# A change to a kernel

A Trainium2 kernel in raw Bass. Each change is traced through the code before it is run; then its result is given, and at the end why.

## The inputs

From the reference program:

~~~python
kernel_name = 'mk_metaformer_d1_conv_nhwc256_391ef7'
~~~

The reference program's inputs, by name, type and shape:

~~~text
x: float32 [4, 64, 64, 256]
L0_ffn_W_gat: float32 [256, 16]
L0_ffn_att_src: float32 [4, 4]
L0_ffn_att_dst: float32 [4, 4]
L0_ffn_b_gat: float32 [16]
L0_ffn_ln_gamma: float32 [16]
L0_ffn_ln_beta: float32 [16]
L0_ffn_W1: float32 [4, 256, 512]
L0_ffn_b1: float32 [4, 512]
L0_ffn_W2: float32 [4, 512, 256]
L0_ffn_b2: float32 [4, 256]
L0_ffn_edge_index: int32 [2, 1048576]
~~~

## The kernel

This version passes the check below. Parts that the changes do not touch are left out, as marked.

~~~python
import numpy as np
import concourse.bass as bass
from concourse import mybir
F32 = mybir.dt.float32
BF16 = mybir.dt.bfloat16
I32 = mybir.dt.int32
ALU = mybir.AluOpType
ACT = mybir.ActivationFunctionType
AX = mybir.AxisListType
P = 128
IMAGES, SIDE, D = 4, 64, 256
M = SIDE * SIDE
TOKENS = IMAGES * M
TILES = TOKENS // P
PAIRS = TILES // 2
PAIRS_OF_IMAGE = M // P // 2
DC = D // P
BANK = 512
CORR_CHUNKS = M // BANK
EXPERTS, HEADS, HID = 4, 4, 512
HC = HID // P
GAT = HEADS * EXPERTS
TAB = HEADS + GAT + HEADS
# ... lines 24 to 27 left out
EQ = 4
# ... lines 29 to 34 left out
MASKED = -1.0e30
SUPER = P
GROUPS = SUPER // 4
SCAT = 128
SCAT_SEMS = 8
SUM_SLOTS = 4
# ... lines 41 to 61 stand in the diff
          ((0, 1), (2, 4), (3, 8), (5, 6), (7, 12), (9, 10), (11, 13), (14, 15)),
          ((1, 3), (2, 5), (4, 8), (6, 9), (7, 11), (10, 13), (12, 14)),
          ((1, 2), (3, 5), (4, 11), (6, 8), (7, 9), (10, 12), (13, 14)),
          ((2, 3), (4, 5), (6, 7), (8, 9), (10, 11), (12, 13)),
# ... lines 66 to 114 left out
    for how, layer, block in plan:
# ... lines 116 to 138 left out
        before = layer
    return out, before, inside
LAYERS = [[(side + a, side + z) for side in (0, WIRES) for a, z in layer] for layer in layers()]
UP_TO_32 = len(LAYERS) - 7
SORT_PLAN = ([("corr", LAYERS[0], by_64)] + [("tile", x, by_64) for x in LAYERS[1:UP_TO_32]]
             + [("swapped", LAYERS[UP_TO_32], by_bit0)] + [("tile", x, by_bit0) for x in LAYERS[UP_TO_32 + 1:-2]])
LAST_PLAN = [("tile", LAYERS[-2], by_bit0), ("swapped", LAYERS[-1], no_block)]
MERGE_PLAN = ([("full", LAYERS[-2], by_bit3), ("tile", LAYERS[-1], by_bit3),
# ... lines 147 to 156 left out
NET_COLS = NET_AT[-1]
def ticks_of_round(plan, first):
    wires = len(SORT_PLAN)
# ... lines 160 to 173 stand in the diff
    r = np.arange(P)
    c[:, C_IDENT:C_IDENT + P] = np.eye(P)
    c[:, C_RANK:C_RANK + P] = (r[:, None] < r[None, :]) + BIG * np.eye(P)
    c[:, C_ONES:C_ONES + P] = 1.0
# ... lines 178 to 199 left out
STAGES = sort_stages()
N_STAGES = len(STAGES)
SPARSE = 4
N_FULL = N_STAGES - SPARSE
MERGES = sorted({p for p, _ in STAGES})
N_CARRIED = 2 * len(MERGES)
FIRST_MERGE = sum(p == WIRES for p, _ in STAGES)
# ... lines 207 to 212 left out
def first_of(p):
    return STAGES.index((p, p))
def edges_of(buf, p, which):
    w, at, apart = ((p // 4, 1, 5), (p // 8, 0, 15))[which]
    return buf.rearrange("p (n m w) -> p n m w", m=2 * p // w, w=w)[:, :, at::apart, :]
# ... lines 218 to 223 left out
    at = set(positions)
# ... lines 225 to 238 left out
        first = min(lo - n * apart for n, (_, lo, _) in enumerate(runs))
# ... lines 240 to 250 left out
        for step in range(1, STEP):
# ... lines 252 to 277 left out
TOP = 1 << (SPARSE - 1)
assert all(RANKS.index(q) == q // STEP for q in RANKS) and KEPT[1] == {M - 1} and KEPT[2] <= KEPT[TOP]
BROUGHT = {8: sorted(KEPT[8]), 4: sorted(KEPT[4] - KEPT[2]), 2: []}
class Tally:
    def __init__(self, engine, sem, base=0):
        self.engine, self.sem, self.base, self.n = engine, sem, base, 0
# ... lines 284 to 286 left out
    def wait(self):
        self.engine.wait_ge(self.sem, self.base + self.n)
# ... lines 289 to 293 left out
def build(nc, x, w_gat, att_src, att_dst, b_gat, ln_gamma, ln_beta, w1, b1, w2, b2, edges, consts, out):
    sb = nc.alloc_sbuf_tensor
    sem = nc.alloc_semaphore
    def scratch(name, shape, dt=F32):
        return nc.dram_tensor(name, shape, dt, kind="Internal").ap()
    settled = [sem(f"settled_{e}") for e in ("vector", "gpsimd", "sync", "tensor", "scalar")]
    xnt_d = scratch("xnt_d", [P, DC, TOKENS])
    hk_d = scratch("hk_d", [P, DC, TOKENS])
# ... lines 302 to 312 left out
    arena = sb("arena", [P, 10 * M], F32)
    xnt = arena[:, 6 * M:8 * M].rearrange("p (c m) -> p c m", c=DC)
    w1s = arena[:, 8 * M:9 * M].rearrange("p (e c f) -> p e c f", e=EXPERTS, c=DC)
    w2s = arena[:, 9 * M:10 * M].rearrange("p (e m f) -> p e m f", e=EXPERTS, m=HC)
# ... lines 317 to 323 stand in the diff
    ones_bf = sb("ones_bf", [P, P], BF16)
    iota_bf = sb("iota_bf", [P, 2, P], BF16)
    many = sb("many", [P, TILES], F32)
    last_row = sb("last_row", [P, TAB], F32)
# ... lines 328 to 330 left out
    psum = nc.alloc_psum_tensor("psum", [P, 8, BANK], F32)
# ... lines 332 to 334 left out
    def carve(first, shape, dt=F32):
# ... lines 336 to 346 left out
    b.arena, b.att_dst, b.att_src, b.b1, b.b1s, b.b2 = (
        arena, att_dst, att_src, b1, b1s, b2)
    b.b2s, b.b_gat, b.carve, b.chunk_tile_d, b.consts, b.counts = (
        b2s, b_gat, carve, chunk_tile_d, consts, counts)
    b.cst, b.edges, b.eps, b.gat, b.gathered_d, b.ident = (
        cst, edges, eps, gat, gathered_d, ident)
    b.iota, b.iota_bf, b.ln_beta, b.ln_gamma, b.loops_d, b.ones = (
        iota, iota_bf, ln_beta, ln_gamma, loops_d, ones)
    b.ones_bf, b.order_bf, b.out_t, b.place_d, b.psum, b.rank_bf = (
        ones_bf, order_bf, out_t, place_d, psum, rank_bf)
    b.sb, b.sem, b.settled, b.sorted_d, b.table_d, b.w1 = (
        sb, sem, settled, sorted_d, table_d, w1)
    b.w1s, b.w2, b.w2s, b.w_gat, b.words_d, b.wtab = (
        w1s, w2, w2s, w_gat, words_d, wtab)
    b.x2_d, b.x_t, b.xnt, b.xnt_d, b.y_d = (
        x2_d, x_t, xnt, xnt_d, y_d)
    b.hk_d, b.net, b.many, b.last_row = hk_d, net, many, last_row
# ... lines 364 to 370 left out
def prepare(nc, b):
    sem, carve, psum = b.sem, b.carve, b.psum
    const_in, weight_in = sem("const_in"), sem("weight_in")
# ... lines 374 to 381 left out
    stats_ready, std_ready, normed, turned, turned_copied = (
        sem("stats_ready"), sem("std_ready"), sem("normed"), sem("turned"), sem("turned_copied"))
# ... lines 384 to 386 left out
    at = 0
# ... lines 388 to 414 left out
    N_E = ECOLS // ECHUNK // 2
    SUBS = ECHUNK // 64
    N_X = TILES // 8
# ... lines 418 to 424 stand in the diff
                sp.dma_start(b.gat[:, n, :], v.rearrange("(o k) -> o k", o=1).broadcast_to([P, GAT])).then_inc(
                    const_in, 16)
            sp.dma_start(b.wtab[:, :, HEADS:HEADS + GAT], b.w_gat.rearrange("(c p) n -> p c n", p=P)).then_inc(
                const_in, 16)
# ... lines 429 to 434 left out
            for e in range(EXPERTS):
                with nc.allow_non_contiguous_dma("biases by hidden unit"):
                    sp.dma_start(b.b1s[:, e, :], b.b1[e].rearrange("(m p) -> p m", p=P)).then_inc(weight_in, 16)
            sp.dma_start(b.b2s[:], b.b2[:, :]).then_inc(weight_in, 16)
            for s in range(2):
                sp.dma_start(xs[s], x_q[s]).then_inc(x_in[s], 16)
            with sp.Fori(0, N_X) as i:
                for s in range(2):
# ... lines 443 to 445 left out
                    sp.dma_start(b.hk_d[:, :, bass.ds(tok, 512)], ht[s]).then_inc(xt_out[s], 16)
                    nxt = ((i * 2 + s + 2) % (TILES // 4))
                    sp.dma_start(xs[s], x_q[bass.ds(nxt, 1)].rearrange("o p q d -> (o p) q d")).then_inc(x_in[s], 16)
            sp.wait_ge(fill_out, 64)
            sp.wait_ge(weight_in, 16 * (EXPERTS + 1))
# ... lines 451 to 580 left out
def rank(nc, b):
    sem, carve, psum = b.sem, b.carve, b.psum
    RING = 4 * RING_GROUPS
    PAIR_OF_HOTS = 2 * SUPER * P
    flat = b.arena[:].bitcast(BF16)
# ... lines 586 to 588 left out
    at = PAIR_OF_HOTS // 2 + RING * P
# ... lines 590 to 607 left out
    carry = carve(at + 2760, [2, P])
# ... lines 609 to 618 left out
    before = carve(0, [CHUNK_COLS, P])
# ... lines 620 to 632 left out
        here, there = slot * SUPER * P + j * P, PAIR_OF_HOTS + (j - 1) % RING * P
        return flat[:, here:here + 2 * (there - here)].rearrange("p (two c) -> p two c", two=2)[:, :, 0:P]
    with nc.Block() as block:
# ... lines 636 to 786 left out
        def _(act):
# ... lines 788 to 802 left out
            with act.Fori(0, SUPERS // 2) as i:
                for s in range(2):
# ... lines 805 to 807 left out
                    nc.scalar.activation(count_bf, psum[:, 4, 0:P], ACT.Copy).then_inc(count_copied, 1)
                    act.wait_ge(carry_sum_ready, k + 1)
                    nc.scalar.activation(carry[0:1, 1 - s, :], psum[0:1, 7, 0:P], ACT.Copy).then_inc(carry_ready, 1)
                    steps_of(k + 1, 1 - s)
        @block.sync
        def _(sp):
# ... lines 814 to 824 left out
def pool_rows(nc, b):
    sem, carve, psum, sb = b.sem, b.carve, b.psum, b.sb
    keys = [b.arena[:, 2 * n * M:2 * (n + 1) * M] for n in range(2)]
    fresh = b.arena[:, 4 * M:6 * M]
    fresh_low = fresh[:, 2 * (M - LO):].rearrange("p (g m) -> p g m", g=2)
# ... lines 830 to 836 stand in the diff
    tt = sb("tt", [P, DC, 2 * P], F32)
    tab = sb("tab", [P, 2, TAB], F32)
    hid = sb("hid", [P, HC, 2 * P], F32)
    ys = sb("ys", [P, 2, D], F32)
# ... lines 841 to 848 left out
    hk_in, rows_in, weight_in = sem("hk_in"), sem("rows_in"), sem("ffn_weight_in")
    fe_ready = [sem(f"fe_ready{s}") for s in range(SLOTS)]
    fe_copied = [sem(f"fe_copied{s}") for s in range(SLOTS)]
    sorted_, carried = sem("sorted"), sem("carried")
    tailed = sem("tailed")
    resid_in, x2_ready, x2_out = sem("resid_in"), sem("x2_ready"), sem("x2_out")
    std_ready, tn_ready, tn_turned, tt_ready = sem("std2_ready"), sem("tn_ready"), sem("tn_turned"), sem("tt_ready")
    tab_ready, tab_copied, tab_out = sem("tab_ready"), sem("tab_copied"), sem("tab_out")
    hid_ready, gelu_ready, y_ready, y_copied = sem("hid_ready"), sem("gelu_ready"), sem("y_ready"), sem("y_copied")
    y_out = sem("y_out")
# ... lines 859 to 861 left out
    x_p = b.x_t.rearrange("(i g) p d -> i p g d", g=2)
    x2_p = b.x2_d.rearrange("(i g) p d -> i p g d", g=2)
    y_p = b.y_d.rearrange("(i g) p (e d) -> i p e g d", g=2, e=EXPERTS)
# ... lines 865 to 902 stand in the diff
            for e in range(EXPERTS):
# ... lines 904 to 996 stand in the diff
            def down(i, e, n):
# ... lines 998 to 1005 stand in the diff
                if first:
# ... lines 1007 to 1048 stand in the diff
                dve.wait_ge(tailed, (i + 1) * SPARSE)
                dve.wait_ge(resid_in, (i + 1) * 16)
                t = Tally(dve, dve_step, base=i * STEPS)
                t.then(nc.vector.tensor_tensor(x2[:], x2[:], pooled[:], ALU.add))
# ... lines 1053 to 1061 left out
            def normalise(i):
# ... lines 1063 to 1068 left out
                last.then_inc(tn_ready, 1)
# ... lines 1070 to 1083 left out
            def sparse(i, s, k, after_first):
                source, target = both[(s - 1) % 2], both[s % 2]
                if s == N_FULL:
                    dve.wait_ge(sorted_, (i + 1) * 2 * N_FULL)
                    dve.wait_ge(carried, (i + 1) * N_CARRIED)
                else:
                    dve.wait_ge(tailed, i * SPARSE + (s - N_FULL))
                if k == 1 and after_first:
                    dve.wait_ge(tn_turned, i)
                for ops, other, op in zip(RANK_OPS if k == 1 else SPARSE_OPS[k], (k, -k), (ALU.max, ALU.min)):
                    for runs in ops:
                        to = pooled[:, :, runs[2]:runs[2] + runs[5]] if k == 1 else covered(target, runs, 0, True)
                        last = nc.vector.tensor_tensor(to, covered(source, runs, 0, k < TOP),
                                                       covered(source, runs, other, k < TOP), op)
                for q in [M - 1] if k == 1 else BROUGHT[k]:
                    at, to = place(q) if k < TOP else q, place(q)
# ... lines 1100 to 1102 left out
            def compare(source, target, p, k):
                hi_in, lo_in = compared(source, p, k)
                hi_out, lo_out = compared(target, p, k)
                nc.vector.tensor_tensor(hi_out, hi_in, lo_in, ALU.max)
                return nc.vector.tensor_tensor(lo_out, hi_in, lo_in, ALU.min)
# ... lines 1108 to 1111 left out
            def bring_together(source, target, g):
                for n in range(0, M // 1024, 2):
                    hi_in, lo_in = block_of(source, n, g), block_of(source, n + 1, g)
                    at = g * M + n * 1024
# ... lines 1116 to 1122 stand in the diff
                        sparse(i, s, k, after_first)
                        continue
                    source, target = keys[(s - 1) % 2], keys[s % 2]
                    whole = edge if s < FIRST_MERGE else 2 * M
# ... lines 1127 to 1134 stand in the diff
                            across = (p, k) in ((1024, 1024), (1024, 512)) or s == FIRST_MERGE
                            dve.wait_ge(sorted_, (i * N_FULL + s) * 2 + (0 if across else h - 1))
                            if h == 0 and k in (p // 4, p // 16):
# ... lines 1138 to 1191 stand in the diff
            def turn(i):
# ... lines 1193 to 1272 stand in the diff
                        pool.wait_ge(scattered[k], i * (2 * per_sem * 16) + (s * per_sem * 16 if s else 0))
                    pool.sem_inc(b.settled[1], 1)
                    col = (i * 2 + s) * SCAT
# ... lines 1276 to 1292 left out
def segment_max(nc, b):
    sem, carve, psum = b.sem, b.carve, b.psum
    N = SUM_SLOTS
    R = range(N)
    MOST = (MAX_CHUNKS + N) // N
    table = carve(0, [TILES, TAB])
    top = carve(TILES * TAB, [TILES, HEADS])
    at = TILES * (TAB + HEADS)
# ... lines 1301 to 1304 left out
    source = [carve(at + 16 * s + 4, [EQ], I32) for s in R]
# ... lines 1306 to 1323 left out
    spread_ready, turned = of_slots("spread_ready"), of_slots("turned")
# ... lines 1325 to 1431 left out
    sem, carve, psum = b.sem, b.carve, b.psum
    W = HEADS + GAT
    table = carve(0, [TILES, TAB])
    top = carve(TILES * TAB, [TILES, HEADS])
    at = TILES * (TAB + HEADS)
# ... lines 1437 to 1462 left out
    info_step, low_ready, hot_ready, turned, copied, looked_up, z_step, exp_ready, value_ready, summed, added = (
        sem_("info_step"), sem_("low_ready"), sem_("hot_ready"), sem_("turned"), sem_("copied"), sem_("looked_up"),
        sem_("z_step"), sem_("exp_ready"), sem_("value_ready"), sem_("summed"), sem_("added"))
# ... lines 1466 to 1592 left out
    sem, carve, psum = b.sem, b.carve, b.psum
    W = HEADS + GAT
    table = carve(0, [TILES, TAB])
    at = TILES * (TAB + HEADS)
# ... lines 1597 to 1610 left out
    place = carve(at + 6784, [TILES, EXPERTS])
# ... lines 1612 to 1614 left out
    step, own_ready, own_exp, var_ready, std_ready, less_ready, gate_exp = (
        sem("route_step"), sem("own_ready"), sem("own_exp"), sem("route_var_ready"), sem("route_std_ready"),
        sem("less_ready"), sem("gate_exp"))
# ... lines 1618 to 1679 left out
    Q, SLOTS = 2, 3
# ... lines 1681 to 1688 left out
    ROUNDS = TILES // Q
# ... lines 1690 to 1757 left out
~~~

## The check

Each version is built for the chip and then run in the instruction-level simulator with its race detector on. The run must end, and the outputs must be finite and agree with the reference within bounds. A version can fail by a data race, a semaphore race, a deadlock, NaN or inf, wrong values, a read of memory that it has not written, or a refusal by the build. The simulator fills memory that was never written with NaN and refuses most reads of bytes that still belong to an earlier tile.

## Change 1, to the kernel above

~~~diff
--- before.py
+++ after.py
@@ -41,21 +41,23 @@
 RING_GROUPS, LAG = 4, 2
 HI_AT = 7 * M + M // 2
 LOW_AT = HI_AT + (ECOLS + SUPER) // 2
-C_IDENT, C_RANK, C_ONES, C_IOTA = 0, P, 2 * P, 3 * P
-C_DIAG = 5 * P
+C_IDENT, C_IOTA = 0, P
+C_LIFT = C_IOTA + 2 * P
+C_MEET = C_LIFT + 1
+C_KEPT = C_MEET + 1
+C_RANK, C_ONES = C_KEPT, C_KEPT + P
+C_DIAG = C_ONES + P
 C_FOLD = C_DIAG + 64
 C_CID = C_FOLD + 16
 C_WINDOW = C_CID + CHUNK_COLS
 C_BEFORE = C_WINDOW + 2 * P - 1
 C_PICK = C_BEFORE + 3 * GROUPS
-C_LIFT = C_PICK + GROUPS
-C_MEET = C_LIFT + 1
-C_ALL = C_MEET + 1
+C_ALL = C_PICK + GROUPS
 C_NET = C_ALL
 WIRES = P
 HALF = WIRES // 2
 UNIT_GROUPS = 4
-SLOTS = 2
+SLOTS = 3
 SORT16 = (((0, 5), (1, 4), (2, 12), (3, 13), (6, 7), (8, 9), (10, 15), (11, 14)),
           ((0, 2), (1, 10), (3, 6), (4, 7), (5, 14), (8, 11), (9, 12), (13, 15)),
           ((0, 8), (1, 3), (2, 11), (4, 13), (5, 9), (6, 10), (7, 15), (12, 14)),
@@ -160,14 +162,49 @@
     at = [NET_AT[n] for n in list(range(wires)) + list(range(first, first + len(plan)))]
     out = [(how, a, layer == halving(2 * WIRES, WIRES)) for (how, layer, _), a in zip(SORT_PLAN + plan, at)]
     return out + [("wires", NET_AT[wires], False)]
-MERGED_ROUNDS = 1
-LO = MERGED_ROUNDS * SLOTS * UNIT_GROUPS * WIRES
-ROUNDS = M // WIRES // UNIT_GROUPS // SLOTS
-FRONT = [ticks_of_round(MERGE_PLAN, len(SORT_PLAN) + 1 + len(LAST_PLAN)) if j < MERGED_ROUNDS else
-         ticks_of_round(LAST_PLAN, len(SORT_PLAN) + 1) for j in range(ROUNDS)]
-TICK_OF = [(j, t) for j in range(ROUNDS) for t in range(len(FRONT[j]))]
-PER_PAIR = len(TICK_OF)
-LAST_FIRST = PER_PAIR - len(FRONT[-1]) + 1
+UNITS = M // WIRES // UNIT_GROUPS
+UNIT_KEYS = UNIT_GROUPS * WIRES
+MERGED_UNITS = 4
+PLAIN_UNITS = UNITS - MERGED_UNITS
+LO = MERGED_UNITS * UNIT_KEYS
+BODY_PAIRS = SLOTS
+PLAIN_TICKS = ticks_of_round(LAST_PLAN, len(SORT_PLAN) + 1)
+MERGED_TICKS = ticks_of_round(MERGE_PLAN, len(SORT_PLAN) + 1 + len(LAST_PLAN))
+BEHIND = 10
+class Stream:
+    def __init__(self, slot):
+        self.entries, self.after_corr, self.after_pair, self.first_wires = [], [], [], []
+        for r in range(BODY_PAIRS):
+            corr = None
+            for u in range(UNITS):
+                if (r * UNITS + u) % SLOTS == slot:
+                    ticks = PLAIN_TICKS if u < PLAIN_UNITS else MERGED_TICKS
+                    corr = len(self.entries) + 1
+                    self.entries += [(r, u, t) for t in range(len(ticks))]
+            self.after_corr.append(corr)
+            self.after_pair.append(len(self.entries))
+def ticks_of_unit(u):
+    return PLAIN_TICKS if u < PLAIN_UNITS else MERGED_TICKS
+STREAMS = [Stream(s) for s in range(SLOTS)]
+BODY = len(STREAMS[0].entries)
+assert all(len(x.entries) == BODY for x in STREAMS)
+def half_tick(h):
+    x, s = divmod(h, SLOTS)
+    n = x - s * BEHIND
+    return s, -(n // BODY), n % BODY
+def found(r, u, t):
+    for h in range(SLOTS * (BODY + SLOTS * BEHIND)):
+        s, n = h % SLOTS, h // SLOTS - h % SLOTS * BEHIND
+        if n >= 0 and STREAMS[s].entries[n % BODY] == (r, u, t):
+            return h
+FIRST_WIRES = [found(r, 0, len(PLAIN_TICKS) - 1) for r in range(BODY_PAIRS)]
+LAST_WIRES = [max(found(r, u, len(ticks_of_unit(u)) - 1) for u in range(UNITS)) for r in range(BODY_PAIRS)]
+LAST_CORR = [max(found(r, u, 0) for u in range(UNITS)) for r in range(BODY_PAIRS)]
+NEXT_CORR = [min(found((r + 1) % BODY_PAIRS, u, 0) for u in range(UNITS)) + (r == BODY_PAIRS - 1) * SLOTS * BODY
+             for r in range(BODY_PAIRS)]
+for r in range(BODY_PAIRS):
+    assert LAST_WIRES[r] < FIRST_WIRES[(r + 1) % BODY_PAIRS] + (r == BODY_PAIRS - 1) * SLOTS * BODY
+    assert LAST_CORR[r] < NEXT_CORR[r]
 C_TOTAL = C_NET + NET_COLS
 def shape_constants():
     c = np.zeros((P, C_TOTAL), np.float32)
@@ -317,7 +354,7 @@
     b1s = sb("b1s", [P, EXPERTS, HC], F32)
     b2s = sb("b2s", [EXPERTS, D], F32)
     wtab = sb("wtab", [P, DC, TAB], F32)
-    cst = sb("cst", [P, C_ALL], F32)
+    cst = sb("cst", [P, max(C_ALL, C_KEPT + UNIT_GROUPS * 2 * P)], F32)
     net = sb("net", [P, NET_COLS], F32)
     gat = sb("gat", [P, 5, GAT], F32)
     rank_bf = sb("rank_bf", [P, P], BF16)
@@ -418,7 +455,7 @@
     with nc.Block() as block:
         @block.sync
         def _(sp):
-            sp.dma_start(b.cst[:], b.consts[:, 0:C_ALL]).then_inc(const_in, 16)
+            sp.dma_start(b.cst[:, 0:C_ALL], b.consts[:, 0:C_ALL]).then_inc(const_in, 16)
             sp.dma_start(b.net[:], b.consts[:, C_NET:]).then_inc(const_in, 16)
             for n, v in enumerate((b.att_src.rearrange("h e -> (h e)"), b.att_dst.rearrange("h e -> (h e)"), b.b_gat,
                                    b.ln_gamma, b.ln_beta)):
@@ -830,7 +867,8 @@
     fresh_high = fresh[:, 0:2 * (M - LO)].rearrange("p (g m) -> p g m", g=2)
     both = [b.arena[:, 2 * n * M:2 * (n + 1) * M].rearrange("p (g m) -> p g m", g=2) for n in range(2)]
     rows = sb("rows", [P, DC, 2 * P], F32)
-    z = [sb(f"z{s}", [P, UNIT_GROUPS, 2 * P], F32) for s in range(SLOTS)]
+    z = [sb(f"z{s}", [P, UNIT_GROUPS, 2 * P], F32)[:] for s in range(SLOTS - 1)]
+    z.append(b.cst[:, C_KEPT:C_KEPT + UNIT_GROUPS * 2 * P].rearrange("p (n q) -> p n q", n=UNIT_GROUPS))
     pooled = sb("pooled", [P, 2, D], F32)
     x2 = sb("x2", [P, 2, D], F32)
     tn = pooled
@@ -865,38 +903,50 @@
     tab_p = b.table_d.rearrange("(i g p) f -> i p g f", g=2, p=P)
     def of(view, i):
         return view[bass.ds(i, 1)].rearrange("o p g d -> (o p) g d")
-    TURNS = 3
-    ALONE_TO = 2 + (PAIRS - 3) % TURNS
+    TURNS = BODY_PAIRS
     assert (PAIRS - 1) % TURNS == 0
-    ADD_AT, DEV_AT, NORM_AT = 4, 7, 8
-    TURN_TICK, TAB_TICK, EXPERT_TICK, EXPERT_TICKS = 24, 27, 31, 20
-    GELU_AFTER, DOWN_AFTER, OUT_AFTER = 3, 6, 9
+    BODIES = PAIRS // TURNS
+    ADD_AT, NORM_AT = 4, 8
+    DEV_AT, TURN_AT, TABLE_AT, EXPERT_AT, EXPERT_APART = 33, 54, 60, 69, 45
+    GELU_AFTER, DOWN_AFTER, OUT_AFTER = 4, 16, 23
     STEPS = 8
-    FRONT_STEPS = N_STAGES - 2
-    FRESH_READ = FIRST_MERGE + 1 if LO > 0 else 1
-    def ticks_of(step):
-        at = [min(PER_PAIR * n // FRONT_STEPS, PER_PAIR) for n in (step, step + 1)]
-        return list(range(*at))
+    H_BODY = SLOTS * BODY
+    def at_half_tick(h):
+        for r in range(BODY_PAIRS):
+            for back in range(2):
+                place = h + back * H_BODY - FIRST_WIRES[r]
+                if 0 <= place < EXPERT_AT + EXPERTS * EXPERT_APART:
+                    yield r, back, place
+    def wires_done(engine, body, r):
+        for s in range(SLOTS):
+            engine.wait_ge(fe_copied[s], body * BODY + STREAMS[s].after_pair[r])
     with nc.Block() as block:
         @block.sync
         def _(sp):
             def load_rows(i):
                 sp.dma_start(rows[:], b.xnt_d[:, :, bass.ds(i * (2 * P), 2 * P)]).then_inc(rows_in, 16)
-            def first_stages_done(i):
+            def corr_done(i):
+                body, r = divmod(i, BODY_PAIRS)
                 for s in range(SLOTS):
-                    sp.wait_ge(fe_ready[s], i * PER_PAIR + LAST_FIRST)
-            def stores(i):
+                    sp.wait_ge(fe_ready[s], body * BODY + STREAMS[s].after_corr[r])
+            def load_next(i):
+                if i + 1 < PAIRS:
+                    corr_done(i)
+                    if (i + 1) % PAIRS_OF_IMAGE == 0:
+                        image = (i + 1) // PAIRS_OF_IMAGE
+                        sp.dma_start(b.xnt[:], b.hk_d[:, :, image * M:(image + 1) * M]).then_inc(hk_in, 16)
+                    load_rows(i + 1)
+            def store_y(i, e):
+                sp.wait_ge(y_copied, i * EXPERTS + (e + 1))
+                sp.dma_start(of(y_p[:, :, e], i), ys[:]).then_inc(y_out, 16)
+            def store_rest(i):
                 sp.wait_ge(x2_ready, i + 1)
                 sp.dma_start(of(x2_p, i), x2[:]).then_inc(x2_out, 16)
+                sp.wait_ge(x2_out, (i + 1) * 16)
+                sp.wait_ge(tn_ready, i + 1)
+                sp.dma_start(x2[:], of(x_p, (i + 1) % PAIRS)).then_inc(resid_in, 16)
                 sp.wait_ge(tab_copied, i + 1)
                 sp.dma_start(of(tab_p, i), tab[:]).then_inc(tab_out, 16)
-                for e in range(EXPERTS):
-                    sp.wait_ge(y_copied, i * EXPERTS + (e + 1))
-                    sp.dma_start(of(y_p[:, :, e], i), ys[:]).then_inc(y_out, 16)
-                nxt = (i + 1) % PAIRS
-                sp.wait_ge(x2_out, (i + 1) * 16)
-                sp.wait_ge(tn_ready, i + 1)
-                sp.dma_start(x2[:], of(x_p, nxt)).then_inc(resid_in, 16)
             sp.dma_start(b.xnt[:], b.hk_d[:, :, 0:M]).then_inc(hk_in, 16)
             load_rows(0)
             sp.dma_start(x2[:], of(x_p, 0)).then_inc(resid_in, 16)
@@ -904,93 +954,88 @@
                 sp.dma_start(b.w1s[:, e], b.w1[e].rearrange("(c p) f -> p c f", p=P)).then_inc(weight_in, 16)
                 sp.dma_start(b.w2s[:, e], b.w2[e].rearrange("(m p) f -> p m f", p=P)).then_inc(weight_in, 16)
             for i in range(2):
-                first_stages_done(i)
-                load_rows(i + 1)
-            for image in range(1, IMAGES + 1):
-                first = PAIRS_OF_IMAGE * (image - 1) - 3 + (image > 1)
-                with sp.Fori(max(first, 0), PAIRS_OF_IMAGE * image - 3) as i:
-                    stores(i)
-                    first_stages_done(i + 2)
-                    load_rows(i + 3)
-                if image < IMAGES:
-                    i = PAIRS_OF_IMAGE * image - 3
-                    stores(i)
-                    first_stages_done(i + 2)
-                    sp.dma_start(b.xnt[:], b.hk_d[:, :, image * M:(image + 1) * M]).then_inc(hk_in, 16)
-                    load_rows(i + 3)
-            for i in range(PAIRS - 3, PAIRS):
-                stores(i)
+                load_next(i)
+            for i in range(PAIRS):
+                store_rest(i)
+                store_y(i, 0)
+                store_y(i, 1)
+                load_next(i + 2)
+                store_y(i, 2)
+                store_y(i, 3)
             sp.wait_ge(resid_in, 16 * (PAIRS + 1))
             sp.wait_ge(x2_out, 16 * PAIRS)
             sp.wait_ge(tab_out, 16 * PAIRS)
             sp.wait_ge(y_out, 16 * PAIRS * EXPERTS)
         @block.tensor
         def _(pe):
-            def front(i, tick, s):
-                j, t = TICK_OF[tick]
-                how, at, _ = FRONT[j][t]
-                if tick == 0 and s == 0:
-                    pe.wait_ge(hk_in, (i // PAIRS_OF_IMAGE + 1) * 16)
-                    pe.wait_ge(rows_in, (i + 1) * 16)
-                if not (isinstance(i, int) and i == 0 and tick == 0):
-                    pe.wait_ge(fe_copied[s], i * PER_PAIR + tick)
+            def front(body, s, n):
+                r, u, t = STREAMS[s].entries[n]
+                how, at, _ = ticks_of_unit(u)[t]
+                pair = body * BODY_PAIRS + r
+                if how == "corr":
+                    pe.wait_ge(hk_in, (pair // PAIRS_OF_IMAGE + 1) * 16)
+                    pe.wait_ge(rows_in, (pair + 1) * 16)
+                if not (isinstance(body, int) and body == 0 and n == 0):
+                    pe.wait_ge(fe_copied[s], body * BODY + n)
                     if how in ("tile", "swapped"):
                         pe.sem_inc(b.settled[3], 1)
                 bank = psum[:, 2 * s:2 * s + 2, :]
-                flat = z[s][:].rearrange("p n q -> p (n q)")
+                flat = z[s].rearrange("p n q -> p (n q)")
                 if how == "corr":
-                    for n in range(UNIT_GROUPS):
-                        key = ((j * SLOTS + s) * UNIT_GROUPS + n) * WIRES
+                    for m in range(UNIT_GROUPS):
+                        key = (u * UNIT_GROUPS + m) * WIRES
                         for c in range(DC):
-                            last = nc.tensor.matmul(bank[:, n // 2, n % 2 * 2 * P:(n % 2 + 1) * 2 * P],
+                            last = nc.tensor.matmul(bank[:, m // 2, m % 2 * 2 * P:(m % 2 + 1) * 2 * P],
                                                     b.xnt[:, c, key:key + WIRES], rows[:, c, :],
                                                     start=(c == 0), stop=(c == DC - 1))
                 elif how == "tile":
-                    for r in range(2):
-                        rr = slice(r * HALF, (r + 1) * HALF)
-                        for n in range(2):
-                            last = nc.tensor.matmul(psum[n * HALF:(n + 1) * HALF, 2 * s + r, :],
-                                                    b.net[rr, at:at + HALF], flat[rr, n * BANK:(n + 1) * BANK],
+                    for q in range(2):
+                        rr = slice(q * HALF, (q + 1) * HALF)
+                        for m in range(2):
+                            last = nc.tensor.matmul(psum[m * HALF:(m + 1) * HALF, 2 * s + q, :],
+                                                    b.net[rr, at:at + HALF], flat[rr, m * BANK:(m + 1) * BANK],
                                                     start=True, stop=True)
                 elif how == "swapped":
-                    for r in range(2):
-                        for n in range(2):
-                            nn = slice(n * HALF, (n + 1) * HALF)
-                            last = nc.tensor.matmul(bank[:, n, :], b.net[nn, at + r * WIRES:at + (r + 1) * WIRES],
-                                                    flat[nn, r * BANK:(r + 1) * BANK], start=(r == 0), stop=(r == 1))
+                    for q in range(2):
+                        for m in range(2):
+                            mm = slice(m * HALF, (m + 1) * HALF)
+                            last = nc.tensor.matmul(bank[:, m, :], b.net[mm, at + q * WIRES:at + (q + 1) * WIRES],
+                                                    flat[mm, q * BANK:(q + 1) * BANK], start=(q == 0), stop=(q == 1))
                 elif how == "full":
-                    for n in range(2):
-                        last = nc.tensor.matmul(bank[:, n, :], b.net[:, at:at + WIRES], flat[:, n * BANK:(n + 1) * BANK],
+                    for m in range(2):
+                        last = nc.tensor.matmul(bank[:, m, :], b.net[:, at:at + WIRES], flat[:, m * BANK:(m + 1) * BANK],
                                                 start=True, stop=True)
                 else:
                     for g in range(2):
-                        for n in range(UNIT_GROUPS):
-                            place = n % 2 * 2 + n // 2 if j < MERGED_ROUNDS else n
+                        for m in range(UNIT_GROUPS):
+                            place = m % 2 * 2 + m // 2 if u >= PLAIN_UNITS else m
                             last = nc.tensor.matmul(bank[:, g, place * WIRES:(place + 1) * WIRES],
-                                                    z[s][:, n, g * P:(g + 1) * P], b.net[:, at:at + WIRES],
+                                                    z[s][:, m, g * P:(g + 1) * P], b.net[:, at:at + WIRES],
                                                     start=True, stop=True)
                 last.then_inc(fe_ready[s], 1)
             def turned(i):
                 pe.wait_ge(tn_ready, i + 1)
+                if not (isinstance(i, int) and i == 0):
+                    pe.wait_ge(y_copied, i * EXPERTS)
                 for c in range(DC):
                     for g in range(2):
-                        last = nc.tensor.transpose(psum[:, 4, (2 * c + g) * P:(2 * c + g + 1) * P],
+                        last = nc.tensor.transpose(psum[:, 6, (2 * c + g) * P:(2 * c + g + 1) * P],
                                                    tn[:, g, c * P:(c + 1) * P], b.ident)
                 last.then_inc(tn_turned, 1)
             def table(i):
                 pe.wait_ge(tt_ready, i + 1)
                 for g in range(2):
                     for c in range(DC):
-                        last = nc.tensor.matmul(psum[:, 5, g * TAB:(g + 1) * TAB], tt[:, c, g * P:(g + 1) * P],
+                        last = nc.tensor.matmul(psum[:, 7, g * TAB:(g + 1) * TAB], tt[:, c, g * P:(g + 1) * P],
                                                 b.wtab[:, c, :], start=(c == 0), stop=(c == DC - 1))
                 last.then_inc(tab_ready, 1)
             def up(i, e, m):
                 if m == 0 and e == 0:
                     pe.wait_ge(tab_copied, i + 1)
                 elif m == 0:
-                    pe.wait_ge(gelu_ready, (i * EXPERTS + e) * HC)
+                    pe.wait_ge(y_copied, i * EXPERTS + e)
                 for c in range(DC):
-                    last = nc.tensor.matmul(psum[:, 4 + m // 2, m % 2 * 2 * P:(m % 2 + 1) * 2 * P],
+                    last = nc.tensor.matmul(psum[:, 6 + m // 2, m % 2 * 2 * P:(m % 2 + 1) * 2 * P],
                                             b.w1s[:, e, c, m * P:(m + 1) * P], tt[:, c, :], start=(c == 0),
                                             stop=(c == DC - 1))
                 last.then_inc(hid_ready, 1)
@@ -998,8 +1043,6 @@
                 g, first = n // 2, n % 2 * 2
                 if n == 0:
                     pe.wait_ge(gelu_ready, (i * EXPERTS + (e + 1)) * HC)
-                    if e > 0 or not (isinstance(i, int) and i == 0):
-                        pe.wait_ge(y_copied, i * EXPERTS + e)
                 for m in (first, first + 1):
                     nc.tensor.matmul(psum[:, 6 + g, 0:D], hid[:, m, g * P:(g + 1) * P], b.w2s[:, e, m, :],
                                      start=(m == 0), stop=False)
@@ -1007,42 +1050,41 @@
                     last = nc.tensor.matmul(psum[:, 6 + g, 0:D], b.ident[0:EXPERTS, e:e + 1].broadcast_to([EXPERTS, P]),
                                             b.b2s[:, :], start=False, stop=True)
                     last.then_inc(y_ready, 1)
-            def ffn_piece(i, tick, half):
-                if half == 0 and tick == TURN_TICK:
+            def ffn_piece(i, place):
+                if place == TURN_AT:
                     turned(i)
-                if half == 0 and tick == TAB_TICK:
+                if place == TABLE_AT:
                     table(i)
                 for e in range(EXPERTS):
-                    at = tick - EXPERT_TICK - e * EXPERT_TICKS
-                    if 0 <= at < HC // 2:
-                        up(i, e, 2 * at + half)
-                    if DOWN_AFTER <= at < DOWN_AFTER + 2:
-                        down(i, e, 2 * (at - DOWN_AFTER) + half)
-            def period(i, has_next, has_last):
-                for tick in range(PER_PAIR):
-                    for half in range(SLOTS):
-                        if has_next:
-                            front(i + 1, tick, half)
-                        if has_last:
-                            ffn_piece(i - 1, tick, half)
-            for tick in range(PER_PAIR):
-                for s in range(SLOTS):
-                    front(0, tick, s)
-            period(0, True, False)
-            pe.wait_ge(weight_in, 32 * EXPERTS)
-            for i in range(1, ALONE_TO):
-                period(i, True, True)
-            with pe.Fori(0, (PAIRS - 1 - ALONE_TO) // TURNS) as n:
-                for r in range(TURNS):
-                    period(n * TURNS + (ALONE_TO + r), True, True)
-            period(PAIRS - 1, False, True)
-            turned(PAIRS - 1)
-            table(PAIRS - 1)
-            for e in range(EXPERTS):
-                for m in range(HC):
-                    up(PAIRS - 1, e, m)
-                for n in range(4):
-                    down(PAIRS - 1, e, n)
+                    at = place - EXPERT_AT - e * EXPERT_APART
+                    if 0 <= at < HC:
+                        if at == 0 and e == 0 and isinstance(i, int):
+                            pe.wait_ge(weight_in, 32 * EXPERTS)
+                        up(i, e, at)
+                    if DOWN_AFTER <= at < DOWN_AFTER + 4:
+                        down(i, e, at - DOWN_AFTER)
+            def half_ticks(body):
+                for h in range(H_BODY):
+                    s, back, n = half_tick(h)
+                    if not isinstance(body, int) or 0 <= (body - back) * BODY_PAIRS + STREAMS[s].entries[n][0] < PAIRS:
+                        front(body - back, s, n)
+                    for r, back, place in at_half_tick(h):
+                        pair = (body - back) * BODY_PAIRS + (r - 2)
+                        if not isinstance(body, int) or 0 <= pair < PAIRS - 2:
+                            ffn_piece(pair, place)
+            half_ticks(0)
+            with pe.Fori(1, BODIES) as n:
+                half_ticks(n)
+            for body in range(BODIES, BODIES + 2):
+                half_ticks(body)
+            for i in (PAIRS - 2, PAIRS - 1):
+                turned(i)
+                table(i)
+                for e in range(EXPERTS):
+                    for m in range(HC):
+                        up(i, e, m)
+                    for n in range(4):
+                        down(i, e, n)
         @block.vector
         def _(dve):
             def residual(i):
@@ -1116,7 +1158,11 @@
                     nc.vector.tensor_tensor(target[:, at:at + 1024], hi_in, lo_in, ALU.max)
                     last = nc.vector.tensor_tensor(target[:, at + 1024:at + 2048], hi_in, lo_in, ALU.min)
                 return last
-            def sort(i, after_first):
+            def carry(source, target, to, p, which, i, s):
+                dve.wait_ge(sorted_, (i * N_FULL + (s + 1)) * 2)
+                nc.vector.tensor_copy(edges_of(target[:, 0:to], p, which),
+                                      edges_of(source[:, 0:to], p, which)).then_inc(carried, 1)
+            def sort(i, body, in_body, after_first):
                 edge = 2 * (M - LO)
                 for s, (p, k) in enumerate(STAGES):
                     if s >= N_FULL:
@@ -1127,8 +1173,7 @@
                     for h in range(2):
                         here = slice(h * whole // 2, (h + 1) * whole // 2)
                         if s == 0 and h == 0:
-                            for n in range(SLOTS):
-                                dve.wait_ge(fe_copied[n], (i + 1) * PER_PAIR)
+                            wires_done(dve, body, in_body)
                             if after_first:
                                 dve.wait_ge(tailed, i * SPARSE)
                         elif s > 0:
@@ -1138,54 +1183,60 @@
                                 dve.wait_ge(carried, i * N_CARRIED + carried_before(s))
                         if s == 0:
                             last = compare(fresh[:, here], target[:, here], p, k)
-                        elif s == FIRST_MERGE and h == 1:
-                            old, new = slice(here.start, edge), slice(edge, 2 * M)
-                            compare(source[:, old], target[:, old], p, k)
-                            last = compare(fresh[:, new], target[:, new], p, k)
+                        elif s == FIRST_MERGE:
+                            old, new = slice(here.start, min(edge, here.stop)), slice(max(edge, here.start), here.stop)
+                            if old.start < old.stop:
+                                last = compare(source[:, old], target[:, old], p, k)
+                            if new.start < new.stop:
+                                last = compare(fresh[:, new], target[:, new], p, k)
                         elif (p, k) == (1024, 1024):
                             last = bring_together(source, target, h)
                         else:
                             last = compare(source[:, here], target[:, here], p, k)
                         last.then_inc(sorted_, 1)
+                        for which in range(2):
+                            if h == 0 and k == p >> (which + 1):
+                                f = first_of(p)
+                                carry(keys[f % 2], keys[(f + 1) % 2], whole, p, which, i, f)
                     if after_first and s == ADD_AT:
                         residual(i - 1)
                     if after_first and s == NORM_AT:
                         normalise(i - 1)
-            sort(0, False)
+            sort(0, 0, 0, False)
             with dve.Fori(0, (PAIRS - 1) // TURNS) as n:
                 for r in range(TURNS):
-                    sort(n * TURNS + (1 + r), True)
+                    sort(n * TURNS + (1 + r), n + (1 + r) // BODY_PAIRS, (1 + r) % BODY_PAIRS, True)
             residual(PAIRS - 1)
             normalise(PAIRS - 1)
         @block.scalar
         def _(act):
-            def front(i, tick):
-                j, t = TICK_OF[tick]
-                how, _, meet = FRONT[j][t]
-                for s in range(SLOTS):
-                    act.wait_ge(fe_ready[s], i * PER_PAIR + (tick + 1))
-                    bank = psum[:, 2 * s:2 * s + 2, :]
-                    flat = z[s][:].rearrange("p n q -> p (n q)").rearrange("p (n q) -> p n q", n=2)
-                    if how == "corr" and j < MERGED_ROUNDS:
-                        for n in range(2):
-                            last = nc.scalar.activation(flat[:, n, :], bank[:, n, :], ACT.Abs,
-                                                        bias=b.cst[:, C_LIFT:C_LIFT + 1],
-                                                        scale=(1.0 - 2.0 * n) / D)
-                    elif how == "corr":
-                        last = nc.scalar.activation(flat, bank, ACT.Abs, bias=b.cst[:, C_LIFT:C_LIFT + 1],
-                                                    scale=1.0 / D)
-                    elif how == "wires":
-                        if tick + 1 == len(FRONT[0]) and s == 0 and not (isinstance(i, int) and i == 0):
-                            act.wait_ge(sorted_, ((i - 1) * N_FULL + FRESH_READ) * 2)
-                        at = (j * SLOTS + s) * UNIT_GROUPS * WIRES
-                        to, at = (fresh_low, at) if at < LO else (fresh_high, at - LO)
-                        last = nc.scalar.activation(to[:, :, at:at + UNIT_GROUPS * WIRES], bank, ACT.Copy,
-                                                    bias=-1.0)
-                    elif meet:
-                        last = nc.scalar.activation(flat, bank, ACT.Abs, bias=b.cst[:, C_MEET:C_MEET + 1])
-                    else:
-                        last = nc.scalar.activation(flat, bank, ACT.Abs)
-                    last.then_inc(fe_copied[s], 1)
+            def front(body, s, n):
+                r, u, t = STREAMS[s].entries[n]
+                how, _, meet = ticks_of_unit(u)[t]
+                pair = body * BODY_PAIRS + r
+                act.wait_ge(fe_ready[s], body * BODY + (n + 1))
+                bank = psum[:, 2 * s:2 * s + 2, :]
+                flat = z[s].rearrange("p n q -> p (n q)").rearrange("p (n q) -> p n q", n=2)
+                if how == "corr" and u >= PLAIN_UNITS:
+                    for m in range(2):
+                        last = nc.scalar.activation(flat[:, m, :], bank[:, m, :], ACT.Abs,
+                                                    bias=b.cst[:, C_LIFT:C_LIFT + 1],
+                                                    scale=(1.0 - 2.0 * m) / D)
+                elif how == "corr":
+                    last = nc.scalar.activation(flat, bank, ACT.Abs, bias=b.cst[:, C_LIFT:C_LIFT + 1],
+                                                scale=1.0 / D)
+                elif how == "wires":
+                    if not (isinstance(body, int) and body == 0 and r == 0):
+                        read = 1 if u < PLAIN_UNITS else FIRST_MERGE + 1
+                        act.wait_ge(sorted_, ((pair - 1) * N_FULL + read) * 2)
+                    to, at = (fresh_high, u * UNIT_KEYS) if u < PLAIN_UNITS else (
+                        fresh_low, (u - PLAIN_UNITS) * UNIT_KEYS)
+                    last = nc.scalar.activation(to[:, :, at:at + UNIT_KEYS], bank, ACT.Copy, bias=-1.0)
+                elif meet:
+                    last = nc.scalar.activation(flat, bank, ACT.Abs, bias=b.cst[:, C_MEET:C_MEET + 1])
+                else:
+                    last = nc.scalar.activation(flat, bank, ACT.Abs)
+                last.then_inc(fe_copied[s], 1)
             def deviation(i):
                 act.wait_ge(dve_step, i * STEPS + 3)
                 nc.scalar.activation(std[:], var[:], ACT.Sqrt).then_inc(std_ready, 1)
@@ -1193,80 +1244,62 @@
                 act.wait_ge(tn_turned, i + 1)
                 if not (isinstance(i, int) and i == 0):
                     act.wait_ge(y_ready, i * EXPERTS * 2)
-                nc.scalar.activation(tt[:].rearrange("p c t -> p (c t)"), psum[:, 4, :], ACT.Copy).then_inc(tt_ready, 1)
+                nc.scalar.activation(tt[:].rearrange("p c t -> p (c t)"), psum[:, 6, :], ACT.Copy).then_inc(tt_ready, 1)
             def table(i):
                 act.wait_ge(tab_ready, i + 1)
                 act.wait_ge(tab_out, i * 16)
-                nc.scalar.activation(tab[:].rearrange("p g f -> p (g f)"), psum[:, 5, 0:2 * TAB], ACT.Copy).then_inc(
+                nc.scalar.activation(tab[:].rearrange("p g f -> p (g f)"), psum[:, 7, 0:2 * TAB], ACT.Copy).then_inc(
                     tab_copied, 1)
-            def hidden(i, e):
-                act.wait_ge(hid_ready, (i * EXPERTS + (e + 1)) * HC)
-                if e > 0 or not (isinstance(i, int) and i == 0):
+            def hidden(i, e, m):
+                act.wait_ge(hid_ready, (i * EXPERTS + e) * HC + (m // 2 * 2 + 2))
+                if m == 0 and (e > 0 or not (isinstance(i, int) and i == 0)):
                     act.wait_ge(y_ready, (i * EXPERTS + e) * 2)
-                for m in range(HC):
-                    nc.scalar.activation(hid[:, m, :], psum[:, 4 + m // 2, m % 2 * 2 * P:(m % 2 + 1) * 2 * P],
-                                         ACT.Gelu, bias=b.b1s[:, e, m:m + 1]).then_inc(gelu_ready, 1)
+                nc.scalar.activation(hid[:, m, :], psum[:, 6 + m // 2, m % 2 * 2 * P:(m % 2 + 1) * 2 * P],
+                                     ACT.Gelu, bias=b.b1s[:, e, m:m + 1]).then_inc(gelu_ready, 1)
             def expert_out(i, e):
                 act.wait_ge(y_ready, (i * EXPERTS + (e + 1)) * 2)
                 if e > 0 or not (isinstance(i, int) and i == 0):
                     act.wait_ge(y_out, (i * EXPERTS + e) * 16)
                 nc.scalar.activation(ys[:], psum[:, 6:8, 0:D], ACT.Copy).then_inc(y_copied, 1)
-            def carry(i, p, which):
-                s = first_of(p)
-                act.wait_ge(sorted_, (i * N_FULL + (s + 1)) * 2)
-                to = 2 * (M - LO) if s < FIRST_MERGE else 2 * M
-                nc.scalar.activation(edges_of(keys[(s + 1) % 2][:, 0:to], p, which),
-                                     edges_of(keys[s % 2][:, 0:to], p, which), ACT.Copy).then_inc(carried, 1)
-            def ffn_piece(i, tick):
-                if tick == TURN_TICK + 1:
+            def ffn_piece(i, place):
+                if place == DEV_AT:
+                    deviation(i)
+                if place == TURN_AT + 2:
                     turn(i)
-                if tick == TAB_TICK + 1:
+                if place == TABLE_AT + 2:
                     table(i)
                 for e in range(EXPERTS):
-                    at = tick - EXPERT_TICK - e * EXPERT_TICKS
-                    if at == GELU_AFTER:
-                        hidden(i, e)
+                    at = place - EXPERT_AT - e * EXPERT_APART
+                    if GELU_AFTER <= at < GELU_AFTER + 2 * HC and (at - GELU_AFTER) % 2 == 0:
+                        hidden(i, e, (at - GELU_AFTER) // 2)
                     if at == OUT_AFTER:
                         expert_out(i, e)
-            def period(i, has_next, has_last):
-                for s, (p, k) in enumerate(STAGES):
-                    ticks = ticks_of(s)
-                    middle = len(ticks) // 2
-                    for tick in ticks[:middle]:
-                        if has_next:
-                            front(i + 1, tick)
-                        if has_last:
-                            ffn_piece(i - 1, tick)
-                    for which in range(2):
-                        if k == p >> (which + 1):
-                            carry(i, p, which)
-                    for tick in ticks[middle:]:
-                        if has_next:
-                            front(i + 1, tick)
-                        if has_last:
-                            ffn_piece(i - 1, tick)
-                    if has_last and s == DEV_AT:
-                        deviation(i - 1)
-            for tick in range(PER_PAIR):
-                front(0, tick)
-            period(0, True, False)
-            for i in range(1, ALONE_TO):
-                period(i, True, True)
-            with act.Fori(0, (PAIRS - 1 - ALONE_TO) // TURNS) as n:
-                for r in range(TURNS):
-                    period(n * TURNS + (ALONE_TO + r), True, True)
-            period(PAIRS - 1, False, True)
-            deviation(PAIRS - 1)
-            turn(PAIRS - 1)
-            table(PAIRS - 1)
-            for e in range(EXPERTS):
-                hidden(PAIRS - 1, e)
-                expert_out(PAIRS - 1, e)
+            def half_ticks(body):
+                for h in range(H_BODY):
+                    s, back, n = half_tick(h)
+                    if not isinstance(body, int) or 0 <= (body - back) * BODY_PAIRS + STREAMS[s].entries[n][0] < PAIRS:
+                        front(body - back, s, n)
+                    for r, back, place in at_half_tick(h):
+                        pair = (body - back) * BODY_PAIRS + (r - 2)
+                        if not isinstance(body, int) or 0 <= pair < PAIRS - 2:
+                            ffn_piece(pair, place)
+            half_ticks(0)
+            with act.Fori(1, BODIES) as n:
+                half_ticks(n)
+            for body in range(BODIES, BODIES + 2):
+                half_ticks(body)
+            for i in (PAIRS - 2, PAIRS - 1):
+                deviation(i)
+                turn(i)
+                table(i)
+                for e in range(EXPERTS):
+                    for m in range(HC):
+                        hidden(i, e, m)
+                    expert_out(i, e)
         @block.gpsimd
         def _(pool):
             per_sem = SCAT // SCAT_SEMS
-            for s in range(SLOTS):
-                pool.wait_ge(fe_copied[s], PER_PAIR)
+            wires_done(pool, 0, 0)
             with pool.Fori(0, ECOLS // SCAT // 2) as i:
                 for s in range(2):
                     for k in range(SCAT_SEMS):
~~~

### Trace

1. Inventory.
- Constants: `C_LIFT` and `C_MEET` move below `C_KEPT` = 386; rank, ones, diag and the rest move above it. `SLOTS` 2 to 3.
- Front end: `LO` 1024 to 2048; three `Stream` lists over bodies of 3 pairs, 8 units per pair.
- `cst` is widened to at least 386 + 1024 = 1410 columns; the constants DMA is limited to `C_ALL`. `z[2]` is an alias of `cst[:, 386:1410]`.
- SP: `load_next`, `store_y`, `store_rest` in one unrolled order.
- PE and ACT: `half_ticks`; front banks 0-5, FFN banks 6-7.
- DVE: `carry` moves here from ACT; the `FIRST_MERGE` split changes; `sort` gets body arguments. Pool waits with `wires_done`.

2. Streams. Unit (r,u) goes to slot (8r+u)%3. Pair 0 plain units use slots 0,1,2,0 and merged 1,2,0,1; pair 1: 2,0,1,2 and 0,1,2,0; pair 2: 1,2,0,1 and 2,0,1,2. Each slot has 4 plain and 4 merged, so BODY = 4(Tp+Tm) on all slots and the assertion holds. Every slot has a unit in every pair, so `corr` is never None. MERGE_PLAN is partly left out, so Tp and Tm stay symbols; a sort of about 28 layers gives Tp near 29 and Tm in the middle thirties.

3. Loop coverage. BODIES = 21: body 0, loop 1..20, then 21 and 22. Pair 63 is body 21, r=0; the range test admits only it there. In loop body 1, a front with `back`=1 is a late entry of pair 2. FFN pair = (body-back)*3+r-2: in body 0 only r=2 gives pair 0; in loop body 1 r=0 gives 1; `back`=1 arises only for r=2, since 249 places after the first wires of r=0 or r=1 end inside the body. Pair -2 never enters the loop. Body 21 gives pairs 60 (rest) and 61; 62 and 63 follow straight-line. Complete.

4. Is the weight wait lost? It needs `isinstance(i, int)` at place 69 of pair 0. FIRST_WIRES[2] is about 3(9+3Tp+3Tm)+1; adding 69 stays below 12(Tp+Tm) when 3(Tp+Tm) exceeds 97. So it falls in body 0, where the index is an int.

5. Front buffers. PE waits `fe_copied[s]` at body*BODY+n before rewriting banks 2s,2s+1; ACT waits `fe_ready[s]` n+1 before reading them and writing z[s]. The counts line up across bodies. Only n=0 of body 0 lacks the wait, with nothing earlier in its slot.

6. rows and xnt. Both are single buffers. `corr_done(i)` takes `after_corr[r]` on all three slots before loading, and PE waits `rows_in` pair+1. `LAST_CORR < NEXT_CORR` puts all of pair i's correlations earlier in PE's order. The image load comes at (i+1)%16==0 after the same wait, and `hk_in` asks pair//16+1. Ordered.

7. Can SP's order lock PE? rows(i+3) follow `store_y(i,1)`, whose copy is at place 69+45+23 = 137 after FIRST_WIRES of pair i+2. The earliest correlation of pair i+3 is 3(20+Tm) after it when r=0: about 165; the other two residues give 3 times about 54 to 60. ACT's `expert_out(i,2)` at 182 needs only store 1. `expert_out(i,3)` at 227 needs store 2, behind `corr_done(i+2)`; those correlations end near 3(10+Tm), about 141. No cycle, with modest slack.

8. Fresh wires against the sort. ACT waits sorted_ of pair-1 at stage 1 (plain) or FIRST_MERGE+1 (merged). Sort(pair-1) needs all wires of pair-1. The last wires of r=0 end near 10+Tp+2Tm; r=1's first are at 20+2Tp+Tm. For r=2, unit 1 at 20+4Tp+2Tm follows 3Tp+3Tm. Across the wrap, B+Tp follows B+20. The assertions pin unit 0; the other units are later by these sums.

9. Deviation and normalise. `normalise(i)` runs after stage 8 of sort(i+1) and needs ACT's deviation, place 33 after the first wires of i+2. If FIRST_MERGE is 9 or later, could merged wires of i+2 precede place 33? Their first is at least about Tp+Tm-20 ticks later, some 130 half ticks. `turned(i)` is at 54, and pair i-1's last expert at 227 comes before it as spacing is near 250. The sparse tail waits `tn_turned`; that transpose needs no later tail.

10. Banks 6 and 7. `turned` waits y_copied i*4, so earlier outputs have been read. `table` writes bank 7 after tt_ready. `up` e=0 waits tab_copied, which follows ACT's read of bank 6 too; later experts wait y_copied. `hidden` waits hid_ready rounded to m//2*2+2, so both writes of its bank have finished; the skill's PSUM page requires guarding by bank and quadrant, and this does so. `down` waits all four gelus, and `expert_out` both halves. Each start flag clears bits only of groups already closed in its bank.

11. hid, ys, tt, tab: hid waits y_ready of the previous expert at m=0; ys waits y_out; tt waits y_ready i*8; tab waits tab_out. x2 is reloaded after x2_out and tn_ready.

12. DVE carry. At stage f+1 after h=0, groups 1 and 6 go from keys[f%2] to keys[(f+1)%2], after stage f is fully counted. The page on VectorE says queue order alone does not make read-after-write safe; the `sorted_` wait supplies it. For which=1 the copy comes after f+2's h=0, whose target is the source array. Does that overwrite groups 0 and 15, of width p/8? Stage k=p/4 starts at p/4, so no. The consumer waits `carried` at k=p/4 and p/16. A self-wait would hang if `carried_before` at p/4 already counted the second copy; its lines are left out, and only the first copy is needed there.

13. FIRST_MERGE: edge = 4096. h=0 gives old 0:4096 and new empty; h=1 gives old empty and new 4096:8192. `last` is set both times. Fresh high holds 4 units of 512 per image row group, low the same. `block_of` is left out; whether it is general in LO cannot be seen.

14. `z[2]` over `cst`: ident 0:128, iota 128:384, lift 384 and meet 385 lie below 386. Rank, ones and the others are destroyed. Rank runs earlier by its role; later phases hold ident and iota, but whether they use `b.ones` stands in lines left out. Growth of `cst` is under about 1.2 KiB and the total cannot be formed.

15. DVE body indices: `n + (1+r)//3`, `(1+r)%3` reach pair 63 as body 21, r=0. Legal operands: a same-dtype SBUF copy on VectorE and fp32 transposes into one bank.

16. Weighing. No printed line yields a fault. The riskiest access is the third stream's z over `cst`, closed as far as printed by `C_KEPT` above lift and meet; after it come hidden `carried_before` and `block_of`. The forecast is a pass.

Verdict before the run: it passes the check (chance of passing: 76 in 100).

### Result

The version passed the check. It also gave the right result on a Trainium2 chip.

## Why change 1 passed

A near version failed with a data race:

~~~text
PsumBankConflict: PSUM bank conflict (core 0): Activation READ(psum) and the earlier PE WRITE(psum) both use PSUM bank 6, partitions 0-31, and nothing orders them: the earlier instruction is PE instruction #101742 and engine Activation is only synchronized with PE instructions through #101740.
Prior Instruction I-20285 :  PE Matmult out=[dt.float32@psum_set+3328:[[4096, 128], [1, 256]]] in=[dt.float32@tt_set+256:[[512, 128], [1, 256]], dt.float32@arena_set+33408:[[40960, 128], [1, 128]]] start_tensor_calc=False stop_tensor_calc=True tile_size=(128, 128) tile_position=(0, 0)  update:S[hid_ready]++1
[cut]
~~~

From that version to this one:

~~~diff
--- before.py
+++ after.py
@@ -1252,5 +1252,5 @@
                     tab_copied, 1)
             def hidden(i, e, m):
-                act.wait_ge(hid_ready, (i * EXPERTS + e) * HC + (m + 1))
+                act.wait_ge(hid_ready, (i * EXPERTS + e) * HC + (m // 2 * 2 + 2))
                 if m == 0 and (e > 0 or not (isinstance(i, int) and i == 0)):
                     act.wait_ge(y_ready, (i * EXPERTS + e) * 2)
~~~

The easiest place to break is the FFN now sharing banks 6 and 7 while ACT works one `m` at a time. `up` writes `psum[:, 6 + m // 2, ...]`, so `m` = 0 and 1 lie in the two halves of bank 6, and 2 and 3 in those of bank 7. The deciding rule is the PSUM page's: guard by bank and quadrant, not by address. A PE write and an ACT read of disjoint columns still collide.

The near version waited for `(m + 1)`. For `m` = 0, ACT could read columns 0-255 of bank 6 once the first pair of matmuls had finished. The message names the PE write at `psum_set+3328`; bank 6 begins at 3072, so this is column 256, the `m` = 1 output, with `tt_set+256` as its c = 1 operand. ACT was synchronized only through #101740, while the write is #101742, two matmuls later.

`m // 2 * 2 + 2` gives 2, 2, 4, 4, so both writers of a bank finish before its first read. The reverse order holds too: `up` with m == 0 waits for `tab_copied` or `y_copied`, `down` waits for all four GELUs, and `expert_out` waits for both halves. The kernel before the change waited for all four with `(i * EXPERTS + (e + 1)) * HC`.

The trace in hindsight. The forecast was right. Step 10 decided it: "`hidden` waits hid_ready rounded to m//2*2+2, so both writes of its bank have finished", the very line that the near version lacked.

One step has a false bound. Step 9: "at least about Tp+Tm-20 ticks later". For r = 2, unit 4 on slot 2 ends at 20+4Tp+3Tm and the first wires end at 10+3Tp+3Tm, a gap of Tp+10 ticks: 39 with the trace's Tp of 29, about 117 half ticks. That still exceeds 33.

Left-out lines carried part of steps 4, 7, 8 and 9 (Tp, Tm), 12 (`carried_before`, `compared`), 13 (`block_of`) and 14 (`b.ones`). The passing run settles those doubts for this version.

To carry over. When a consumer's wait is split from once per group to once per piece, check that each wait covers every writer of the PSUM bank being read, not only the writer of the columns read.
